# A change to a kernel

A Trainium2 kernel in raw Bass. Each change is traced through the code before it is run; then its result is given, and at the end why.

## The inputs

From the reference program:

~~~python
kernel_name = 'mk_xattn_seq_d2_seqx_r2_f3b50f'
~~~

The reference program's inputs, by name, type and shape:

~~~text
x: float32 [16, 512, 512]
ctx_1024: float32 [16, 77, 512]
mask_Bx1xSxS2_fk0: float32 [16, 1, 512, 77]
mask_1xS2_bf0: bool [1, 77]
L0_xattn_Wq: float32 [512, 512]
L0_xattn_bq: float32 [512]
L0_xattn_Wk: float32 [512, 512]
L0_xattn_bk: float32 [512]
L0_xattn_Wv: float32 [512, 512]
L0_xattn_bv: float32 [512]
L0_xattn_Wo: float32 [512, 512]
L0_xattn_bo: float32 [512]
L0_xattn_gamma: float32 [512]
L0_xattn_beta: float32 [512]
L1_xattn_m_norm_w: float32 [512]
L1_xattn_in_proj_w: float32 [512, 2320]
L1_xattn_conv_w: float32 [1280, 4]
L1_xattn_conv_b: float32 [1280]
L1_xattn_dt_bias: float32 [16]
L1_xattn_A_log: float32 [16]
L1_xattn_D_skip: float32 [16]
L1_xattn_gnorm_w: float32 [1024]
L1_xattn_out_proj_w: float32 [1024, 512]
L1_xattn_ca_ln_w: float32 [512]
L1_xattn_ca_ln_b: float32 [512]
L1_xattn_Wq: float32 [512, 512]
L1_xattn_Wk: float32 [512, 512]
L1_xattn_Wv: float32 [512, 512]
L1_xattn_Wo: float32 [512, 512]
~~~

## The kernel

This version passes the check below. Parts that the changes do not touch are left out, as marked.

~~~python
import math
from contextlib import ExitStack
import concourse.bass as bass
from concourse import mybir
F32 = mybir.dt.float32
F32R = mybir.dt.float32r
U8 = mybir.dt.uint8
ALU = mybir.AluOpType
ACT = mybir.ActivationFunctionType
AX_X = mybir.AxisListType.X
P = 128
D = 512
KT = D // P
S = 512
TQ = S // P
C = 77
H0, HD0 = 16, 32
H1, HD1 = 8, 64
HPT = P // HD0
DI = 1024
MI = DI // P
HM = 16
# ... lines 23 to 28 left out
KV_TILE = 112
SHARED = 10240
class Signal:
    def __init__(self, sem, per=1, step=1):
        self.sem = sem
# ... lines 34 to 36 left out
class Signals:
    def __init__(self, nc, prefix):
        self.nc, self.prefix, self.sems = nc, prefix, []
    def one(self, name, per=1, step=1):
        self.sems.append(self.nc.alloc_semaphore(f"{self.prefix}_{name}"))
        return Signal(self.sems[-1], per, step)
    def dma(self, name, per=1):
        return self.one(name, per, 16)
# ... lines 45 to 51 left out
    def wait_ge(self, signal, row=0, k=None):
        count = signal.count(row, k)
        if count > self.met.get(signal.sem, 0):
            self.met[signal.sem] = count
            self.engine.wait_ge(signal.sem, count)
def turns(order, lags, rows, **stages):
    for t in range(rows + max(lags.values())):
# ... lines 59 to 62 left out
        for c, left in running.items():
            assert sum(1 for _ in left) == 0, c
def mm3(e, out, w, x, start=True, stop=True):
    e.matmul(out, w[0], x[0], start=start, stop=False)
    e.matmul(out, w[0], x[1], start=False, stop=False)
    return e.matmul(out, w[1], x[0], start=False, stop=stop)
def tiles(vector, width=P):
    return vector.rearrange("(m p) -> p m", p=width)
def spread(vector, parts=P):
# ... lines 72 to 207 stand in the diff
    END = SLOTS + SQUARE + 3
    QR, PR, XR, RR, YR = 2, 2, 4, 6, 4
    with ExitStack() as ctx:
        def sb(name, shape, dt=F32):
# ... lines 212 to 217 stand in the diff
        win = shared[:, 0:KT * (2 * CONVD + HM - 2 * NS)].rearrange("p (k n) -> p k n", k=KT)
        norm = shared[:, win.shape[1] * win.shape[2]:win.shape[1] * win.shape[2] + KT]
        qt = sb("qt", [P, QR, S])
        kt = sb("kt", [P, 2, KT, C])
        v = sb("v", [C, 2, D])
        m_in, mf = sb("m_in", [C, S]), sb("mf", [C, 2, S])
        pt = sb("pt", [C, PR, HPT, S])
        rd, nr, cn = sb("rd", [P, S]), sb("nr", [P, S]), sb("cn", [P, S])
# ... lines 226 to 243 stand in the diff
        xT_loaded = [s.dma(f"xT{k}_loaded") for k in range(KT)]
        x_high, x_low = s.one("x_high"), s.one("x_low")
        keys_loaded, values_loaded = ([s.dma(f"{n}{i}_loaded") for i in range(2)] for n in ("keys", "values"))
        mask_loaded, factor = s.dma("mask_loaded"), s.one("factor")
        q_summed, q_ready, scored, masked, clipped, exped = (s.one(n) for n in ("q_summed", "q_ready", "scored", "masked", "clipped", "exped"))
        weighed, logged, guessed, corrected, inverse, divided = (s.one(n) for n in ("weighed", "logged", "guessed", "corrected", "inverse", "divided"))
        c_high, c_low, x_biased = s.one("c_high"), s.one("c_low"), s.one("x_biased")
        x_loaded, y_stored = ([s.dma(f"{n}{i}") for i in range(r)] for n, r in (("x_loaded", XR), ("y_stored", YR)))
# ... lines 252 to 254 left out
        rms_ready, rinv_log, rinv_guess, rinv_step, rinv_stored = s.one("rms_ready"), s.one("rinv_log"), s.one("rinv_guess"), s.one("rinv_step", 4), s.dma("rinv_stored")
        win_loaded, norm_loaded = s.dma("win_loaded"), s.dma("norm_loaded")
        block = ctx.enter_context(nc.Block())
        def last(b):
            return b * KT + KT - 1
        @block.tensor
        def tensor_program(e):
            w = Waiter(e)
            def score(i):
# ... lines 264 to 267 left out
                for j in range(HPT):
                    part = slice(j * HD0, (j + 1) * HD0)
                    done = e.matmul(ps[0:C, j, :], kt[part, b % 2, m, :], qt[part, i % QR, :], start=True, stop=True)
                done.then_inc(scored.sem, 1)
            def query(i):
                b, m = divmod(i, KT)
                for k in range(KT):
                    w.wait_ge(wq_low, k)
                    w.wait_ge(x_low, b * KT + k)
                    w.wait_ge(q_ready, i - 1)
                    done = mm3(e, ps[:, QUERY, :], [w_[:, k, m * P:(m + 1) * P] for w_ in wq], [x_[:, b % 2, k, :] for x_ in xs], k == 0, k == KT - 1)
                done.then_inc(q_summed.sem, 1)
            def weigh(i):
# ... lines 281 to 285 left out
                for j in range(HPT):
                    h = HPT * m + j
                    e.matmul(ps[j * HD0:(j + 1) * HD0, VALUE, :], v[:, b % 2, h * HD0:(h + 1) * HD0], pt[:, i % PR, j, :], start=True, stop=True)
                for j in range(HPT):
                    done = e.matmul(ps[j * HD0:(j + 1) * HD0, TOTAL, :], ones[:], pt[:, i % PR, j, :], start=True, stop=True)
                done.then_inc(weighed.sem, 1)
            def project(i):
                b, q = divmod(i, TQ)
                w.wait_ge(summed, i - 1)
                for k in range(KT):
                    w.wait_ge(wo_low, k)
                    w.wait_ge(c_low, b * KT + k)
                    done = mm3(e, ps[:, OUT, :], [c_[:, b % 2, k, q * P:(q + 1) * P] for c_ in cs], [w_[:, k, :] for w_ in wo], k == 0, k == KT - 1)
# ... lines 299 to 308 left out
        @block.scalar
        def scalar_program(e):
            w = Waiter(e)
            e.dma_start(bo[:], spread(a["bo0"])).then_inc(bo_loaded.sem, 16)
            e.dma_start(gamma[:], spread(a["gamma0"])).then_inc(gamma_loaded.sem, 16)
            e.dma_start(beta[:], spread(a["beta0"])).then_inc(beta_loaded.sem, 16)
# ... lines 315 to 321 stand in the diff
                w.wait_ge(weighed, i)
                w.wait_ge(inverse, i - 1)
                e.activation(rd[:], ps[:, TOTAL, :], ACT.Ln).then_inc(logged.sem, 1)
                w.wait_ge(logged, i)
                e.activation(rd[:], rd[:], ACT.Exp, scale=-1.0).then_inc(guessed.sem, 1)
# ... lines 327 to 333 stand in the diff
            def square(i):
                b, q = divmod(i, TQ)
                w.wait_ge(rms_ready, b - 1)
                w.wait_ge(shifted, i)
                w.wait_ge(squared, i - 1)
                e.activation(sq[:], y[:, i % YR, :], ACT.Square, scale=D ** -0.5, accum_out=ms[:, q:q + 1]).then_inc(squared.sem, 1)
            def root(b, v_, y_, ready, log, guess_):
                w.wait_ge(ready, b)
                e.activation(y_[:], v_[:], ACT.Ln).then_inc(log.sem, 1)
                w.wait_ge(log, b)
# ... lines 344 to 350 stand in the diff
                    guess(t - DIVIDE)
                if 0 <= t - SQUARE < SLOTS:
                    square(t - SQUARE)
                if KT + t < SLOTS:
                    split_x(KT + t)
                if t < KT:
                    w.wait_ge(wo_loaded[t])
                    e.activation(wo[0][:, t, :], raw["wo"][:, t, :], ACT.Copy, scale=1.0).then_inc(wo_high.sem, 1)
                if t < SLOTS:
# ... lines 360 to 362 left out
                    e.activation(qt[:, t % QR, :], ps[:, QUERY, :], ACT.Identity, bias=bq[:, t % KT:t % KT + 1]).then_inc(q_ready.sem, 1)
                if 0 <= t - NORM < SLOTS:
                    normalise(t - NORM)
                if 0 <= t - ROOT < SLOTS and (t - ROOT) % TQ == TQ - 1:
                    b = (t - ROOT) // TQ
                    w.wait_ge(normed, last(b - 1))
# ... lines 369 to 373 left out
                if 0 <= t - DIVIDE < SLOTS:
                    b, m = divmod(t - DIVIDE, KT)
                    w.wait_ge(divided, t - DIVIDE)
                    w.wait_ge(projected, last(b - 2))
                    e.activation(cs[0][:, b % 2, m, :], cn[:], ACT.Copy).then_inc(c_high.sem, 1)
                if 0 <= t - MASK < SLOTS:
                    i = t - MASK
                    w.wait_ge(clipped, i)
                    e.activation(pt[:, i % PR, :, :], pt[:, i % PR, :, :], ACT.Exp).then_inc(exped.sem, 1)
# ... lines 383 to 390 stand in the diff
            def mask_factor(b):
                w.wait_ge(mask_loaded, b)
                w.wait_ge(masked, last(b - 2))
                e.tensor_scalar(mf[:, b % 2, :], m_in[:], 0.5, 0.5, ALU.mult, ALU.add).then_inc(factor.sem, 1)
            def add_rest(i):
# ... lines 396 to 402 stand in the diff
                e.bn_stats(st[:, q, :], res[:, i % RR, :]).then_inc(stats.sem, 1)
                w.wait_ge(stats, i)
                w.wait_ge(shift_ready, b - 2)
                e.memset(spare[:, q:q + 1], 0.0)
                e.bn_aggr(mv[:, b % 2, q, :], st[:, q, :]).then_inc(means.sem, 1)
            def divide(i):
                w.wait_ge(guessed, i)
                w.wait_ge(divided, i - 1)
                e.tensor_tensor(nr[:], ps[:, TOTAL, :], rd[:], ALU.mult).then_inc(corrected.sem, 1)
                w.wait_ge(corrected, i)
                e.scalar_tensor_tensor(out=nr[:], in0=nr[:], scalar=2.0, in1=rd[:], op0=ALU.subtract, op1=ALU.mult).then_inc(inverse.sem, 1)
# ... lines 414 to 427 stand in the diff
                    w.wait_ge(factor, i // KT)
                    w.wait_ge(weighed, i - PR)
                    e.tensor_tensor(pt[:, i % PR, :, :], ps[0:C, 0:HPT, :], mf[:, i // KT % 2, :].unsqueeze(1).broadcast_to([C, HPT, S]), ALU.mult).then_inc(masked.sem, 1)
                if 0 <= t - DIVIDE < SLOTS:
                    divide(t - DIVIDE)
# ... lines 433 to 441 left out
        def gpsimd_program(e):
            w = Waiter(e)
            e.memset(ones[:], 1.0).then_inc(ones_set.sem, 1)
            def refine(b, v_, y_, t_, guess, step):
# ... lines 446 to 450 left out
                e.tensor_scalar(t_[:], t_[:], -0.5, 1.5, ALU.mult, ALU.add).then_inc(step.sem, 1)
                w.wait_ge(step, b, 2)
                e.tensor_tensor(y_[:], y_[:], t_[:], ALU.mult).then_inc(step.sem, 1)
            def split_x(i):
                b, k = divmod(i, KT)
                w.wait_ge(x_high, i)
                e.tensor_tensor(xs[1][:, b % 2, k, :], x_in[:, k, :], xs[0][:, b % 2, k, :].bitcast(F32), ALU.subtract).then_inc(x_low.sem, 1)
            for k in range(KT):
                split_x(k)
            for t in range(END):
                if 0 <= t - ROOT < SLOTS and (t - ROOT) % TQ == TQ - 1:
                    b = (t - ROOT) // TQ
                    w.wait_ge(means, last(b))
                    w.wait_ge(rstd_step, b - 1)
                    e.tensor_scalar(var[:], mv[:, b % 2, :, 1], EPS, None, ALU.add).then_inc(var_ready.sem, 1)
                if 0 <= t - SQUARE - 1 < SLOTS and (t - SQUARE - 1) % TQ == TQ - 1:
                    b = (t - SQUARE - 1) // TQ
                    w.wait_ge(squared, last(b))
                    w.wait_ge(rinv_step, b - 1)
                    e.tensor_scalar(rms[:], ms[:], EPS, None, ALU.add).then_inc(rms_ready.sem, 1)
                if 0 <= t - DIVIDE - 1 < SLOTS:
# ... lines 472 to 474 left out
                    e.tensor_tensor(cs[1][:, b % 2, m, :], cn[:], cs[0][:, b % 2, m, :].bitcast(F32), ALU.subtract).then_inc(c_low.sem, 1)
                if 0 <= t - NORM < SLOTS:
# ... lines 477 to 480 left out
                    e.tensor_tensor(y[:, i % YR, :], y[:, i % YR, :], gamma[:], ALU.mult).then_inc(scaled.sem, 1)
                    w.wait_ge(scaled, i)
                    e.tensor_tensor(y[:, i % YR, :], y[:, i % YR, :], beta[:], ALU.add).then_inc(shifted.sem, 1)
                if KT + t < SLOTS:
                    split_x(KT + t)
                if 0 <= t - PROJECT + 1 < SLOTS:
                    i = t - PROJECT + 1
                    w.wait_ge(x_loaded[i % XR], i // XR)
                    w.wait_ge(bo_loaded)
                    e.tensor_tensor(xb[:, i % XR, :], xb[:, i % XR, :], bo[:], ALU.add).then_inc(x_biased.sem, 1)
                if 0 <= t - ROOT < SLOTS and (t - ROOT) % TQ == TQ - 1:
                    b = (t - ROOT) // TQ
                    refine(b, var, rstd, tmp, rstd_guess, rstd_step)
                    w.wait_ge(normed, last(b - 1))
# ... lines 495 to 501 left out
        def sync_program(e):
            w = Waiter(e)
            def load_xT(i):
                b, k = divmod(i, KT)
                w.wait_ge(x_low, i - KT)
                e.dma_start(x_in[:, k, :], wide(a["xT"][b])[:, k, :]).then_inc(xT_loaded[k].sem, 16)
            def load_keys(b):
                w.wait_ge(scored, last(b - 2))
                e.dma_start(kt[:, b % 2, :, :], scratch["k0"].rearrange("m p t -> p m t")[:, :, b * C:(b + 1) * C]).then_inc(keys_loaded[b % 2].sem, 16)
                w.wait_ge(factor, b - 1)
                e.dma_start(m_in[:], a["maskT"][b]).then_inc(mask_loaded.sem, 16)
# ... lines 513 to 521 stand in the diff
                e.dma_start(raw["wo"][:, k, :], wide(a["Wo0"])[:, k, :]).then_inc(wo_loaded[k].sem, 16)
            load_values(0)
            for k in range(KT):
                load_xT(KT + k)
            for t in range(END):
                if 0 <= t - SQUARE < SLOTS:
# ... lines 528 to 530 left out
                    e.dma_start(scratch["y"][b, :, q, :], y[:, i % YR, :]).then_inc(y_stored[i % YR].sem, 16)
                if t + 2 * KT < SLOTS:
                    load_xT(t + 2 * KT)
                if t == SLOTS:
                    w.wait_ge(q_summed, last(rows - 1))
                    e.dma_start(norm, tiles(a["norm1"]), allow_slow_non_contiguous=True).then_inc(norm_loaded.sem, 16)
                    e.dma_start(win, wide(a["Win"])).then_inc(win_loaded.sem, 16)
                if 0 <= t - PROJECT + 3 < SLOTS:
# ... lines 539 to 541 left out
                    e.dma_start(xb[:, i % XR, :], a["x"][b, q * P:(q + 1) * P, :]).then_inc(x_loaded[i % XR].sem, 16)
# ... lines 543 to 547 left out
                if 0 <= t - SQUARE - 2 < SLOTS and (t - SQUARE - 2) % TQ == TQ - 1:
                    b = (t - SQUARE - 2) // TQ
                    w.wait_ge(rinv_step, b)
                    e.dma_start(scratch["rinv"][b], rinv[:]).then_inc(rinv_stored.sem, 16)
            for n in range(YR):
                w.wait_ge(y_stored[n], SLOTS // YR - 1)
# ... lines 554 to 556 left out
def mamba(nc, a, scratch, shared, rows):
    ZC, XC, BC, CC, DC = 0, DI, 2 * DI, 2 * DI + NS, 2 * DI + 2 * NS
# ... lines 559 to 561 left out
    LATE = S - P
    GR = 3
    with ExitStack() as ctx:
        def sb(name, shape, dt=F32):
            return ctx.enter_context(nc.sbuf_tensor(f"mb_{name}", shape, dt))
        sb("shared", [P, SHARED])
        wi = [sb(f"wi{h}", [P, KT, DC + HM], F32R) for h in "hl"]
        wo, gw = [sb(f"wo{h}", [P, MI, D], F32R) for h in "hl"], sb("gw", [P, MI])
# ... lines 570 to 574 left out
        d1 = sb("d1", [HM, S])
        ps = ctx.enter_context(nc.psum_tensor("mb_ps", [P, 8, 512], F32))
        s = Signals(nc, "mb")
        ctx.callback(s.clear)
        places = iter(range(0, SHARED, S))
        def part(*shape):
            n = math.prod(shape)
            start = [next(places) for _ in range(n // S)][0]
            flat = shared[:, start:start + n]
            names = " ".join("abc"[:len(shape)])
            return flat.rearrange(f"p ({names}) -> p {names}", **dict(zip("abc", shape)))
        raw = shared[:, 0:KT * (DC + HM)].rearrange("p (k n) -> p k n", k=KT)
        nw = shared[:, KT * (DC + HM):KT * (DC + HM) + KT]
        small_loaded, eyes_loaded = s.dma("small_loaded", 5), s.dma("eyes_loaded", TQ)
        dtb_loaded, am_loaded = s.dma("dtb_loaded"), s.dma("am_loaded")
        wi_high, wi_low, am_exp, am_ready = s.one("wi_high"), s.one("wi_low"), s.one("am_exp"), s.one("am_ready")
        y, ri = sb("y", [P, TQ, D]), sb("ri", [P, TQ])
        yt = [sb(f"y{h}", [P, KT, S], F32R) for h in "hl"]
        cv, xs, sz = part(2, S), part(3, S), part(3, S)
# ... lines 594 to 596 left out
        us = [sb(f"us{h}", [P, 2, S], F32R) for h in "hl"]
        bk, ct, g = sb("bk", [P, TQ, P]), sb("ct", [P, S]), sb("g", [P, S])
# ... lines 599 to 603 left out
        wo_loaded, wo_high, wo_low = [s.dma(f"wo{q}_loaded") for q in range(TQ)], s.one("wo_high"), s.one("wo_low")
# ... lines 605 to 630 left out
        with ExitStack() as c2:
            block = c2.enter_context(nc.Block())
            @block.tensor
            def tensor_program(e):
# ... lines 635 to 690 left out
                def project_out(b, m, q):
                    i = b * MI + m
                    w.wait_ge(wo_low, m)
# ... lines 694 to 769 left out
            def scalar_program(e):
# ... lines 771 to 822 left out
                for j in range(2):
                    e.dma_start(skip[j * 64:(j + 1) * 64, :], a["skip"].rearrange("(m j) -> j m", j=2)[j:j + 1, :].broadcast_to([64, MI]),
                                allow_slow_non_contiguous=True).then_inc(small_loaded.sem, 16)
# ... lines 826 to 1101 left out
def layer1(nc, a, scratch, out, rows):
# ... lines 1103 to 1105 left out
    IR, HR, NR, SR, LR = 3, 6, 2, 3, 3
    with ExitStack() as ctx:
        def sb(name, shape, dt=F32):
            return ctx.enter_context(nc.sbuf_tensor(f"l1_{name}", shape, dt))
        wq, wo = ([sb(f"{n}{h}", [P, KT, D], F32R) for h in "hl"] for n in ("wq", "wo"))
# ... lines 1111 to 1116 left out
        xt = [sb(f"x{n}", [P, 2, KT, S], F32R) for n in "hl"]
# ... lines 1118 to 1123 left out
        cs = [sb(f"c{n}", [P, 2, KT, S], F32R) for n in "hl"]
# ... lines 1125 to 1129 left out
        ps = ctx.enter_context(nc.psum_tensor("l1_ps", [P, 8, 512], F32))
        mask, lw, lb = sb("mask", [P, C], U8), sb("lw", [P, KT]), sb("lb", [P, KT])
        raw = {"wq": qt[:, 0, :, :], "wo": qt[:, 1, :, :]}
# ... lines 1133 to 1135 left out
        wq_loaded, wo_loaded = ([s.dma(f"{n}{k}_loaded") for k in range(KT)] for n in ("wq", "wo"))
        wq_high, wo_high, wq_low, wo_low = (s.one(n) for n in ("wq_high", "wo_high", "wq_low", "wo_low"))
# ... lines 1138 to 1142 left out
        rest_loaded, stored = ([s.dma(f"{n}{i}") for i in range(LR)] for n in ("rest_loaded", "stored"))
# ... lines 1144 to 1152 left out
        def last(b):
            return b * TQ + TQ - 1
        @block.tensor
        def tensor_program(e):
# ... lines 1157 to 1164 left out
            def score(i):
# ... lines 1166 to 1169 left out
                for m in range(KT):
                    for j in range(2):
                        part = slice(j * HD1, (j + 1) * HD1)
# ... lines 1173 to 1228 left out
        def scalar_program(e):
# ... lines 1230 to 1239 left out
            def root_u(b):
                w.wait_ge(h_ready, last(b - 1))
                root(b, vu, ru, vu_ready, ru_log, ru_guess)
            def root_h(b):
                w.wait_ge(normed, last(b - 1))
# ... lines 1245 to 1247 left out
            for t in range(END):
                if 0 <= t - TURN < SLOTS:
# ... lines 1250 to 1252 left out
                    w.wait_ge(q_summed, last(b - 2))
                    e.activation(xt[0][:, b % 2, :, q * P:(q + 1) * P], ps[:, XN, :].rearrange("p (k t) -> p k t", k=KT), ACT.Copy).then_inc(xt_high.sem, 1)
                if 0 <= t - SPREAD < SLOTS:
                    i = t - SPREAD
                    b, q = divmod(i, TQ)
                    for j in range(2):
                        w.wait_ge(p_turned, 2 * i + j)
                        w.wait_ge(valued, last(b - 2))
                        e.activation(pt[:, b % 2, j, :, q * P:(q + 1) * P], ps[0:C, PT + j, :].rearrange("c (m t) -> c m t", m=KT), ACT.Copy).then_inc(p_ready.sem, 1)
# ... lines 1262 to 1272 left out
                if 0 <= t - NORM < SLOTS:
# ... lines 1274 to 1277 left out
                    e.activation(xn[:, i % NR, :], h[:, i % HR, :], ACT.Identity, bias=shift[:, q:q + 1], scale=rstd[:, q:q + 1]).then_inc(normed.sem, 1)
                if t < SLOTS and t % TQ == TQ - 1:
                    root_h(t // TQ)
                if t < KT:
                    w.wait_ge(wq_loaded[t])
                    e.activation(wq[0][:, t, :], raw["wq"][:, t, :], ACT.Copy, scale=lw[:, t:t + 1]).then_inc(wq_high.sem, 1)
                if KT <= t < 2 * KT:
                    w.wait_ge(wo_loaded[t - KT])
                    e.activation(wo[0][:, t - KT, :], raw["wo"][:, t - KT, :], ACT.Copy, scale=1.0).then_inc(wo_high.sem, 1)
                if 0 <= t - QUERY < SLOTS:
# ... lines 1288 to 1290 left out
                    w.wait_ge(scored, last(b - 2))
                    w.wait_ge(wo_low if b % 2 else wq_low, KT - 1)
                    e.activation(qt[:, b % 2, m, :], ps[:, QU, :], ACT.Identity, bias=qb[:, m:m + 1]).then_inc(q_ready.sem, 1)
                if 0 <= t - VALUE < SLOTS:
# ... lines 1295 to 1297 left out
                    w.wait_ge(projected, last(b - 2))
                    e.activation(cs[0][:, b % 2, m, :], ps[:, VA, :], ACT.Copy).then_inc(c_high.sem, 1)
        @block.vector
        def vector_program(e):
            w = Waiter(e)
            def refine(b, v_, y_, t_, guess, step):
# ... lines 1304 to 1308 left out
                e.tensor_scalar(t_[:], t_[:], -0.5, 1.5, ALU.mult, ALU.add).then_inc(step.sem, 1)
                w.wait_ge(step, b, 2)
                e.tensor_tensor(y_[:], y_[:], t_[:], ALU.mult).then_inc(step.sem, 1)
            def mean_square(b):
                w.wait_ge(ss_loaded, b)
                w.wait_ge(ru_step, b - 1)
                e.tensor_scalar(vu[:], ss[:], 1.0 / DI, EPS, ALU.mult, ALU.add).then_inc(vu_ready.sem, 1)
# ... lines 1316 to 1322 left out
            e.tensor_scalar(keep[:], neg[:], -1.0, 1.0, ALU.mult, ALU.add).then_inc(keep_ready.sem, 1)
            w.wait_ge(keep_ready)
            e.tensor_scalar(neg[:], neg[:], MASKED, None, ALU.mult).then_inc(neg_ready.sem, 1)
            for t in range(END):
# ... lines 1327 to 1333 left out
                if 0 <= t - PROJECT - 1 < SLOTS:
# ... lines 1335 to 1337 left out
                    w.wait_ge(stored[i % LR], i // LR - 1)
                    e.tensor_tensor(ot[:, i % LR, :], ps[:, OU, :], rest[:, i % LR, :], ALU.add).then_inc(out_ready.sem, 1)
                if 0 <= t - SCORE < SLOTS:
# ... lines 1341 to 1345 left out
                    e.tensor_tensor(sc[:, r, :, :, :], ps[:, SC:SC + 2, 0:KT * C].rearrange("p a (m c) -> p a m c", m=KT),
                                    neg[:].unsqueeze(1).unsqueeze(1).broadcast_to([P, 2, KT, C]), ALU.add).then_inc(biased.sem, 1)
# ... lines 1348 to 1352 left out
                if 0 <= t - TURN < SLOTS:
# ... lines 1354 to 1357 left out
                    e.tensor_tensor(xt[1][:, b % 2, :, cols], ps[:, XN, :].rearrange("p (k t) -> p k t", k=KT),
                                    xt[0][:, b % 2, :, cols].bitcast(F32), ALU.subtract).then_inc(xt_low.sem, 1)
                if t < SLOTS:
# ... lines 1361 to 1367 left out
                    e.scalar_tensor_tensor(out=h[:, i % HR, :], in0=o_in[:, i % IR, :], scalar=ru[:, q:q + 1], in1=y_in[:, i % IR, :],
                                           op0=ALU.mult, op1=ALU.add).then_inc(h_ready.sem, 1)
# ... lines 1370 to 1375 left out
                    if q == TQ - 1:
                        w.wait_ge(means, i)
                        w.wait_ge(rstd_step, b - 1)
                        e.tensor_scalar(var[:], mv[:, :, 1], EPS, None, ALU.add).then_inc(var_ready.sem, 1)
                    if q == 2 and b + 1 < rows:
                        mean_square(b + 1)
                if t < KT:
                    w.wait_ge(wq_high, t)
                    e.scalar_tensor_tensor(out=wq[1][:, t, :], in0=raw["wq"][:, t, :], scalar=lw[:, t:t + 1], in1=wq[0][:, t, :].bitcast(F32),
                                           op0=ALU.mult, op1=ALU.subtract).then_inc(wq_low.sem, 1)
# ... lines 1386 to 1388 left out
                if KT <= t < 2 * KT:
                    k = t - KT
                    w.wait_ge(wo_high, k)
                    e.scalar_tensor_tensor(out=wo[1][:, k, :], in0=raw["wo"][:, k, :], scalar=1.0, in1=wo[0][:, k, :].bitcast(F32),
                                           op0=ALU.mult, op1=ALU.subtract).then_inc(wo_low.sem, 1)
# ... lines 1394 to 1398 left out
                if 0 <= t - VALUE < SLOTS:
# ... lines 1400 to 1402 left out
                    e.tensor_tensor(cs[1][:, b % 2, m, :], ps[:, VA, :], cs[0][:, b % 2, m, :].bitcast(F32), ALU.subtract).then_inc(c_low.sem, 1)
        @block.gpsimd
        def gpsimd_program(e):
            w = Waiter(e)
            def keep_keys(b):
                w.wait_ge(keep_ready)
                w.wait_ge(keys_loaded, b)
                w.wait_ge(scored, last(b - 2))
                e.tensor_tensor(km[:, b % 2, :, :], kt[:], keep[:].unsqueeze(1).broadcast_to([P, KT, C]), ALU.mult).then_inc(keys_kept.sem, 1)
            keep_keys(0)
            for t in range(END):
                if 0 <= t - SCORE - 1 < SLOTS:
                    i = t - SCORE - 1
                    w.wait_ge(inverse, i)
                    e.tensor_tensor(sc[:, i % SR, :, :, :], sc[:, i % SR, :, :, :],
                                    rs[:, i % SR, :, :].unsqueeze(3).broadcast_to([P, 2, KT, C]), ALU.mult).then_inc(weighted.sem, 1)
# ... lines 1419 to 1421 left out
        def sync_program(e):
            w = Waiter(e)
            def load(i):
                b, q = divmod(i, TQ)
                w.wait_ge(h_ready, i - IR)
                e.dma_start(o_in[:, i % IR, :], scratch["o"][b, :, q, :]).then_inc(o_loaded[i % IR].sem, 16)
                e.dma_start(y_in[:, i % IR, :], scratch["y"][b, :, q, :]).then_inc(y_loaded[i % IR].sem, 16)
            def load_squares(b):
                w.wait_ge(vu_ready, b - 1)
                e.dma_start(ss[:], scratch["ssq"][b]).then_inc(ss_loaded.sem, 16)
            def load_keys(b):
                w.wait_ge(keys_kept, b - 1)
                e.dma_start(kt[:], scratch["k1"].rearrange("m p t -> p m t")[:, :, b * C:(b + 1) * C]).then_inc(keys_loaded.sem, 16)
            def load_values(b):
                w.wait_ge(valued, last(b - 2))
                e.dma_start(v[:, b % 2, :], scratch["v1"][b * C:(b + 1) * C, :]).then_inc(values_loaded[b % 2].sem, 16)
            load_squares(0)
            for i in range(IR):
                load(i)
            for k in range(KT):
                e.dma_start(raw["wq"][:, k, :], wide(a["Wq1"])[:, k, :]).then_inc(wq_loaded[k].sem, 16)
            e.dma_start(eye[:], a["eye"]).then_inc(eye_loaded.sem, 16)
            for k in range(KT):
                e.dma_start(raw["wo"][:, k, :], wide(a["Wo1"])[:, k, :]).then_inc(wo_loaded[k].sem, 16)
            load_keys(0)
            load_values(0)
            for t in range(END):
                if t % TQ == 0 and t // TQ + 1 < rows:
                    load_squares(t // TQ + 1)
                if t < SLOTS:
                    b, q = divmod(t, TQ)
                    w.wait_ge(h_ready, t)
                    e.dma_start(scratch["h"][b, :, q, :], h[:, t % HR, :]).then_inc(h_stored[t % HR].sem, 16)
                if t + IR < SLOTS:
                    load(t + IR)
                if 0 <= t - PROJECT + 2 < SLOTS:
# ... lines 1458 to 1461 left out
                    e.dma_start(rest[:, i % LR, :], scratch["h"][b, :, q, :]).then_inc(rest_loaded[i % LR].sem, 16)
                if 0 <= t - PROJECT - 1 < SLOTS:
# ... lines 1464 to 1466 left out
                    e.dma_start(out[b, q * P:(q + 1) * P, :], ot[:, i % LR, :]).then_inc(stored[i % LR].sem, 16)
# ... lines 1468 to 1471 left out
            for n in range(LR):
                w.wait_ge(stored[n], (SLOTS - 1 - n) // LR)
def build(nc, a, out):
    rows = a["x"].shape[0]
    tokens = a["ctxT"].shape[1]
# ... lines 1477 to 1483 stand in the diff
    mamba(nc, a, scratch, shared, rows)
    layer1(nc, a, scratch, out, rows)
def kernel(**inputs):
    import numpy as np
    from concourse import bacc
    from concourse.bass_utils import run_bass_kernel_spmd
    get = lambda n: np.asarray(inputs[n])
    l0, l1 = (lambda n: get(f"L0_xattn_{n}")), (lambda n: get(f"L1_xattn_{n}"))
    ctx = get("ctx_1024")
    arrays = {
        "x": get("x"), "xT": get("x").transpose(0, 2, 1), "ctxT": ctx.transpose(2, 0, 1).reshape(ctx.shape[2], -1),
        "maskT": get("mask_Bx1xSxS2_fk0")[:, 0].transpose(0, 2, 1), "kmask": get("mask_1xS2_bf0"),
        "Wq0": l0("Wq"), "bq0": l0("bq"), "Wk0": l0("Wk"), "bk0": l0("bk"), "Wv0": l0("Wv"), "bv0": l0("bv"),
# ... lines 1497 to 1499 left out
        "lnw": l1("ca_ln_w"), "lnb": l1("ca_ln_b"), "Wq1": l1("Wq"), "Wk1": l1("Wk"), "Wv1": l1("Wv"), "Wo1": l1("Wo"),
# ... lines 1501 to 1504 left out
    for name, array in arrays.items():
        maps[f"in_{name}"] = np.ascontiguousarray(array)
        args[name] = nc.dram_tensor(f"in_{name}", array.shape, mybir.dt.from_np(array.dtype), kind="ExternalInput").ap()
    out = nc.dram_tensor("out", get("x").shape, F32, kind="ExternalOutput").ap()
    build(nc, args, out)
    return run_bass_kernel_spmd(nc, [maps], core_ids=[0]).results[0]["out"]
~~~

## The check

Each version is built for the chip and then run in the instruction-level simulator with its race detector on. The run must end, and the outputs must be finite and agree with the reference within bounds. A version can fail by a data race, a semaphore race, a deadlock, NaN or inf, wrong values, a read of memory that it has not written, or a refusal by the build. The simulator fills memory that was never written with NaN and refuses most reads of bytes that still belong to an earlier tile.

## Change 1, to the kernel above

~~~diff
--- before.py
+++ after.py
@@ -72,136 +72,164 @@
     return vector.rearrange("(a n) -> a n", a=1).broadcast_to([parts, vector.shape[0]])
 def wide(matrix):
     return matrix.rearrange("(k p) n -> p k n", p=P)
-def keys_values(nc, a, scratch):
+def keys_values(nc, a, scratch, first_x, first_wq):
     with ExitStack() as ctx:
         def sb(name, shape, dt=F32):
             return ctx.enter_context(nc.sbuf_tensor(f"kv_{name}", shape, dt))
-        rows = a["ctxT"].shape[1] // KV_TILE
-        wk = [sb(f"wk{l}", [P, KT, D]) for l in range(2)]
-        wv_raw = [sb(f"wv{l}", [P, KT, D]) for l in range(2)]
-        wv = [[sb(f"wv{l}{h}", [P, KT, D], F32R) for h in "hl"] for l in range(2)]
+        T = a["ctxT"].shape[1]
+        VT = [slice(n, min(n + P, T)) for n in range(0, T, P)]
+        KB = [slice(n, min(n + 416, T)) for n in range(0, T, 416)]
+        NV, NK = len(VT), KT * len(KB)
+        VBANKS, KBANKS, RING = 6, 2, 4
+        KEYS = [(m, n) for m in range(KT) for n in range(len(KB))]
+        names = ("wv0", "wk0", "wv1", "wk1")
+        raw = {n: sb(f"{n}", [P, KT, D]) for n in names}
+        x_in, xs = sb("x_in", [P, KT, T]), [sb(f"x{h}", [P, KT, T], F32R) for h in "hl"]
+        ws = {n: [sb(f"{n}{h}", [P, KT, D], F32R) for h in "hl"] for n in names}
         bk, bv = sb("bk", [P, KT]), sb("bv", [P, D])
-        x_in, x_f = sb("x_in", [P, KT, KV_TILE]), sb("x_f", [P, KT, KV_TILE])
-        x_s = [sb(f"x_{h}", [P, KT, KV_TILE], F32R) for h in "hl"]
-        k0s, k1s = sb("k0s", [P, KT, KV_TILE]), sb("k1s", [P, KT, KV_TILE])
-        v_s = [sb(f"v{l}", [KV_TILE, D]) for l in range(2)]
+        ks, vs = sb("ks", [P, RING, 416]), sb("vs", [P, RING, D])
         ps = ctx.enter_context(nc.psum_tensor("kv_ps", [P, 8, 512], F32))
         s = Signals(nc, "kv")
         ctx.callback(s.clear)
-        x_loaded = s.dma("x_loaded")
-        wv_loaded = [[s.dma(f"wv{l}{k}_loaded") for k in range(KT)] for l in range(2)]
-        wk_loaded = [s.dma(f"wk{l}_loaded") for l in range(2)]
+        x_loaded = [s.dma(f"x{k}_loaded") for k in range(KT)]
+        w_loaded = {n: [s.dma(f"{n}{k}_loaded") for k in range(KT)] for n in names}
         bk_loaded, bv_loaded = s.dma("bk_loaded"), s.dma("bv_loaded")
-        wv_high, wv_low = s.one("wv_high", 2 * KT), s.one("wv_low", 2 * KT)
-        x_high, x_low, x_copied = s.one("x_high"), s.one("x_low"), s.one("x_copied")
-        v_summed, k_summed = [s.one(f"v{l}_summed") for l in range(2)], [s.one(f"k{l}_summed") for l in range(2)]
-        v_ready = [s.one(f"v{l}_ready") for l in range(2)]
-        k0_ready, k1_ready = s.one("k0_ready"), s.one("k1_ready")
-        k0_stored, k1_stored = s.dma("k0_stored"), s.dma("k1_stored")
-        v_stored = [s.dma(f"v{l}_stored") for l in range(2)]
+        x_high, x_low = s.one("x_high"), s.one("x_low")
+        w_high, w_low = ({n: s.one(f"{n}_{part}") for n in names} for part in ("high", "low"))
+        v_summed, v_ready, k_summed, k_ready = (s.one(n) for n in ("v_summed", "v_ready", "k_summed", "k_ready"))
+        v_stored, k_stored = ([s.dma(f"{n}{i}_stored") for i in range(RING)] for n in "vk")
+        first_loaded = s.dma("first_loaded", 2 * KT)
         block = ctx.enter_context(nc.Block())
-        def columns(b):
-            return slice(b * KV_TILE, (b + 1) * KV_TILE)
         @block.tensor
         def tensor_program(e):
             w = Waiter(e)
-            for b in range(rows):
-                for l in range(2):
-                    for k in range(KT):
-                        w.wait_ge(x_low, b)
-                        w.wait_ge(wv_low, 0, l * KT + k)
-                        w.wait_ge(v_ready[l], b - 1)
-                        last = mm3(e, ps[0:KV_TILE, l, :], [x_s[0][:, k, :], x_s[1][:, k, :]],
-                                   [wv[l][0][:, k, :], wv[l][1][:, k, :]], k == 0, k == KT - 1)
-                    last.then_inc(v_summed[l].sem, 1)
-                for l in range(2):
-                    w.wait_ge(x_copied, b)
-                    w.wait_ge(wk_loaded[l])
-                    w.wait_ge(k1_ready if l else k0_ready, b - 1)
-                    for m in range(KT):
-                        for k in range(KT):
-                            last = e.matmul(ps[:, 2 + l, m * KV_TILE:(m + 1) * KV_TILE],
-                                            wk[l][:, k, m * P:(m + 1) * P], x_f[:, k, :], start=(k == 0), stop=(k == KT - 1))
-                    last.then_inc(k_summed[l].sem, 1)
+            def values(l, i, k):
+                j = l * NV + i
+                tokens = VT[i]
+                w.wait_ge(x_low, k)
+                w.wait_ge(w_low[f"wv{l}"], k)
+                w.wait_ge(v_ready, j - VBANKS)
+                done = mm3(e, ps[0:tokens.stop - tokens.start, j % VBANKS, :], [x_[:, k, tokens] for x_ in xs], [w_[:, k, :] for w_ in ws[f"wv{l}"]], k == 0, k == KT - 1)
+                if k == KT - 1:
+                    done.then_inc(v_summed.sem, 1)
+            def keys(l, i):
+                j = l * NK + i
+                m, n = KEYS[i]
+                tokens = KB[n]
+                for k in range(KT):
+                    w.wait_ge(x_low, k)
+                    w.wait_ge(w_low[f"wk{l}"], k)
+                    w.wait_ge(k_ready, j - KBANKS)
+                    done = mm3(e, ps[:, VBANKS + j % KBANKS, 0:tokens.stop - tokens.start], [w_[:, k, m * P:(m + 1) * P] for w_ in ws[f"wk{l}"]],
+                               [x_[:, k, tokens] for x_ in xs], k == 0, k == KT - 1)
+                done.then_inc(k_summed.sem, 1)
+            for k in range(KT):
+                for i in range(VBANKS):
+                    values(0, i, k)
+            for i in range(NK):
+                keys(0, i)
+            for l, i in [(0, i) for i in range(VBANKS, NV)] + [(1, i) for i in range(NV)]:
+                for k in range(KT):
+                    values(l, i, k)
+            for i in range(NK):
+                keys(1, i)
         @block.scalar
         def scalar_program(e):
             w = Waiter(e)
-            for l in range(2):
-                for k in range(KT):
-                    w.wait_ge(wv_loaded[l][k])
-                    e.activation(wv[l][0][:, k, :], wv_raw[l][:, k, :], ACT.Copy).then_inc(wv_high.sem, 1)
-            def split(b):
-                w.wait_ge(x_loaded, b)
-                w.wait_ge(v_summed[1], b - 1)
-                e.activation(x_s[0][:], x_in[:], ACT.Copy).then_inc(x_high.sem, 1)
-            for t in range(rows + 1):
-                if t < rows:
-                    split(t)
-                b = t - 1
-                if b < 0:
-                    continue
-                w.wait_ge(v_summed[1], b)
-                w.wait_ge(v_stored[1], b - 1)
-                e.activation(v_s[1][:], ps[0:KV_TILE, 1, :], ACT.Copy).then_inc(v_ready[1].sem, 1)
-                w.wait_ge(k_summed[1], b)
-                w.wait_ge(k1_stored, b - 1)
-                e.activation(k1s[:], ps[:, 3, 0:KT * KV_TILE].rearrange("p (m t) -> p m t", m=KT), ACT.Copy).then_inc(k1_ready.sem, 1)
+            def split_w(n, k):
+                w.wait_ge(w_loaded[n][k])
+                e.activation(ws[n][0][:, k, :], raw[n][:, k, :], ACT.Copy).then_inc(w_high[n].sem, 1)
+            def finish_keys(l, i):
+                j = l * NK + i
+                m, n = KEYS[i]
+                width = KB[n].stop - KB[n].start
+                w.wait_ge(k_summed, j)
+                w.wait_ge(k_stored[j % RING], j // RING - 1)
+                if l:
+                    e.activation(ks[:, j % RING, 0:width], ps[:, VBANKS + j % KBANKS, 0:width], ACT.Copy).then_inc(k_ready.sem, 1)
+                else:
+                    w.wait_ge(bk_loaded)
+                    e.activation(ks[:, j % RING, 0:width], ps[:, VBANKS + j % KBANKS, 0:width], ACT.Identity, bias=bk[:, m:m + 1]).then_inc(k_ready.sem, 1)
+            for k in range(KT):
+                w.wait_ge(x_loaded[k])
+                e.activation(xs[0][:, k, :], x_in[:, k, :], ACT.Copy).then_inc(x_high.sem, 1)
+                split_w("wv0", k)
+            for k in range(KT):
+                split_w("wk0", k)
+            for i in range(NK):
+                if i in (3, 6):
+                    for k in range(KT):
+                        split_w(names[i // 3 + 1], k)
+                finish_keys(0, i)
+            for i in range(NK):
+                finish_keys(1, i)
         @block.vector
         def vector_program(e):
             w = Waiter(e)
-            for l in range(2):
+            def split_w(n, k):
+                w.wait_ge(w_high[n], k)
+                e.tensor_tensor(ws[n][1][:, k, :], raw[n][:, k, :], ws[n][0][:, k, :].bitcast(F32), ALU.subtract).then_inc(w_low[n].sem, 1)
+            def finish_values(l, i):
+                j = l * NV + i
+                width = VT[i].stop - VT[i].start
+                w.wait_ge(v_summed, j)
+                w.wait_ge(v_stored[j % RING], j // RING - 1)
+                if l:
+                    e.tensor_copy(vs[0:width, j % RING, :], ps[0:width, j % VBANKS, :]).then_inc(v_ready.sem, 1)
+                else:
+                    w.wait_ge(bv_loaded)
+                    e.tensor_tensor(vs[0:width, j % RING, :], ps[0:width, j % VBANKS, :], bv[0:width, :], ALU.add).then_inc(v_ready.sem, 1)
+            for k in range(KT):
+                w.wait_ge(x_high, k)
+                e.tensor_tensor(xs[1][:, k, :], x_in[:, k, :], xs[0][:, k, :].bitcast(F32), ALU.subtract).then_inc(x_low.sem, 1)
+                split_w("wv0", k)
+            for k in range(KT):
+                split_w("wk0", k)
+            for i in range(VBANKS):
+                finish_values(0, i)
+            for n in ("wv1", "wk1"):
                 for k in range(KT):
-                    w.wait_ge(wv_loaded[l][k])
-                    w.wait_ge(wv_high, 0, l * KT + k)
-                    e.scalar_tensor_tensor(out=wv[l][1][:, k, :], in0=wv_raw[l][:, k, :], scalar=1.0, in1=wv[l][0][:, k, :].bitcast(F32),
-                                           op0=ALU.mult, op1=ALU.subtract).then_inc(wv_low.sem, 1)
-            for t in range(rows + 1):
-                if t < rows:
-                    w.wait_ge(x_high, t)
-                    e.tensor_tensor(x_s[1][:], x_in[:], x_s[0][:].bitcast(F32), ALU.subtract).then_inc(x_low.sem, 1)
-                b = t - 1
-                if b >= 0:
-                    w.wait_ge(v_summed[0], b)
-                    w.wait_ge(bv_loaded)
-                    w.wait_ge(v_stored[0], b - 1)
-                    e.tensor_tensor(v_s[0][:], ps[0:KV_TILE, 0, :], bv[0:KV_TILE, :], ALU.add).then_inc(v_ready[0].sem, 1)
-                    w.wait_ge(k_summed[0], b)
-                    w.wait_ge(bk_loaded)
-                    w.wait_ge(k0_stored, b - 1)
-                    e.tensor_tensor(k0s[:], ps[:, 2, 0:KT * KV_TILE].rearrange("p (m t) -> p m t", m=KT),
-                                    bk[:].unsqueeze(2).broadcast_to([P, KT, KV_TILE]), ALU.add).then_inc(k0_ready.sem, 1)
-                if t < rows:
-                    w.wait_ge(x_loaded, t)
-                    w.wait_ge(k_summed[1], t - 1)
-                    e.tensor_copy(x_f[:], x_in[:]).then_inc(x_copied.sem, 1)
+                    split_w(n, k)
+            for l, i in [(0, i) for i in range(VBANKS, NV)] + [(1, i) for i in range(NV)]:
+                finish_values(l, i)
         @block.sync
         def sync_program(e):
             w = Waiter(e)
-            def load(b):
-                w.wait_ge(x_copied, b - 1)
-                w.wait_ge(x_low, b - 1)
-                e.dma_start(x_in[:], a["ctxT"].rearrange("(k p) t -> p k t", p=P)[:, :, columns(b)]).then_inc(x_loaded.sem, 16)
-            load(0)
-            for l in range(2):
+            def store_values(l, i):
+                j = l * NV + i
+                w.wait_ge(v_ready, j)
+                e.dma_start(scratch[f"v{l}"][VT[i], :], vs[0:VT[i].stop - VT[i].start, j % RING, :]).then_inc(v_stored[j % RING].sem, 16)
+            def store_keys(l, i):
+                j = l * NK + i
+                m, n = KEYS[i]
+                w.wait_ge(k_ready, j)
+                e.dma_start(scratch[f"k{l}"][m, :, KB[n]], ks[:, j % RING, 0:KB[n].stop - KB[n].start]).then_inc(k_stored[j % RING].sem, 16)
+            for k in range(KT):
+                e.dma_start(x_in[:, k, :], a["ctxT"].rearrange("(k p) t -> p k t", p=P)[:, k, :]).then_inc(x_loaded[k].sem, 16)
+                e.dma_start(raw["wv0"][:, k, :], wide(a["Wv0"])[:, k, :]).then_inc(w_loaded["wv0"][k].sem, 16)
+            for n in names[1:]:
                 for k in range(KT):
-                    e.dma_start(wv_raw[l][:, k, :], wide(a[f"Wv{l}"])[:, k, :]).then_inc(wv_loaded[l][k].sem, 16)
-            for l in range(2):
-                e.dma_start(wk[l][:], wide(a[f"Wk{l}"])).then_inc(wk_loaded[l].sem, 16)
-            e.dma_start(bk[:], tiles(a["bk0"]), allow_slow_non_contiguous=True).then_inc(bk_loaded.sem, 16)
-            e.dma_start(bv[:], spread(a["bv0"])).then_inc(bv_loaded.sem, 16)
-            for t in range(1, rows + 1):
-                if t < rows:
-                    load(t)
-                b = t - 1
-                w.wait_ge(k0_ready, b)
-                e.dma_start(scratch["k0"].rearrange("m p t -> p m t")[:, :, columns(b)], k0s[:]).then_inc(k0_stored.sem, 16)
-                w.wait_ge(k1_ready, b)
-                e.dma_start(scratch["k1"].rearrange("m p t -> p m t")[:, :, columns(b)], k1s[:]).then_inc(k1_stored.sem, 16)
-                for l in range(2):
-                    w.wait_ge(v_ready[l], b)
-                    e.dma_start(scratch[f"v{l}"][columns(b), :], v_s[l][:]).then_inc(v_stored[l].sem, 16)
-            for stored in (k0_stored, k1_stored, *v_stored):
-                w.wait_ge(stored, rows - 1)
+                    e.dma_start(raw[n][:, k, :], wide(a[f"W{n[1:]}"])[:, k, :]).then_inc(w_loaded[n][k].sem, 16)
+                if n == "wk0":
+                    e.dma_start(bk[:], tiles(a["bk0"]), allow_slow_non_contiguous=True).then_inc(bk_loaded.sem, 16)
+                    e.dma_start(bv[:], spread(a["bv0"])).then_inc(bv_loaded.sem, 16)
+            for i in range(VBANKS):
+                store_values(0, i)
+            for i in range(NK):
+                store_keys(0, i)
+            w.wait_ge(w_low["wv0"], KT - 1)
+            w.wait_ge(x_low, KT - 1)
+            for k in range(KT):
+                e.dma_start(first_x[:, k, :], wide(a["xT"][0])[:, k, :]).then_inc(first_loaded.sem, 16)
+                e.dma_start(first_wq[:, k, :], wide(a["Wq0"])[:, k, :]).then_inc(first_loaded.sem, 16)
+            for l, i in [(0, i) for i in range(VBANKS, NV)] + [(1, i) for i in range(NV)]:
+                store_values(l, i)
+            for i in range(NK):
+                store_keys(1, i)
+            w.wait_ge(first_loaded)
+            for n, stored in ((2 * NV, v_stored), (2 * NK, k_stored)):
+                for r in range(RING):
+                    w.wait_ge(stored[r], (n - 1 - r) // RING)
 def layer0(nc, a, scratch, shared, rows):
     SLOTS = rows * KT
     MASK, WEIGH, DIVIDE, PROJECT, ROOT, NORM, SQUARE = 1, 2, 3, 7, 8, 12, 13
@@ -212,6 +240,7 @@
             return ctx.enter_context(nc.sbuf_tensor(f"l0_{name}", shape, dt))
         x_in = sb("x_in", [P, KT, S])
         xs = [sb(f"x{h}", [P, 2, KT, S], F32R) for h in "hl"]
+        y = sb("y", [P, YR, D])
         wq, wo = ([sb(f"{n}{h}", [P, KT, D], F32R) for h in "hl"] for n in ("wq", "wo"))
         bq, bo, gamma, beta = sb("bq", [P, KT]), sb("bo", [P, D]), sb("gamma", [P, D]), sb("beta", [P, D])
         ones = sb("ones", [C, HD0])
@@ -226,18 +255,17 @@
         cs = [sb(f"c{h}", [P, 2, KT, S], F32R) for h in "hl"]
         xb = sb("xb", [P, XR, D])
         res = sb("res", [P, RR, D])
-        y = sb("y", [P, YR, D])
         sq = sb("sq", [P, D])
         st, mv = sb("st", [P, TQ, 6]), sb("mv", [P, 2, TQ, 2])
         var, rstd, tmp, shift = sb("var", [P, TQ]), sb("rstd", [P, TQ]), sb("tmp", [P, TQ]), sb("shift", [P, TQ])
         ms, rms, rinv, tmp2 = sb("ms", [P, TQ]), sb("rms", [P, TQ]), sb("rinv", [P, TQ]), sb("tmp2", [P, TQ])
         spare = sb("spare", [1, TQ])
         ps = ctx.enter_context(nc.psum_tensor("l0_ps", [P, 8, 512], F32))
-        raw = {"wq": res, "wo": y}
+        raw = {"wq": y, "wo": res}
         QUERY, VALUE, TOTAL, OUT = 4, 5, 6, 7
         s = Signals(nc, "l0")
         ctx.callback(s.clear)
-        wq_loaded, wo_loaded = ([s.dma(f"{n}{k}_loaded") for k in range(KT)] for n in ("wq", "wo"))
+        wo_loaded = [s.dma(f"wo{k}_loaded") for k in range(KT)]
         wq_high, wo_high, wq_low, wo_low = (s.one(n) for n in ("wq_high", "wo_high", "wq_low", "wo_low"))
         bq_loaded, bo_loaded, gamma_loaded, beta_loaded = (s.dma(n) for n in ("bq_loaded", "bo_loaded", "gamma_loaded", "beta_loaded"))
         bq_scaled, ones_set = s.one("bq_scaled"), s.one("ones_set")
@@ -315,7 +343,7 @@
             e.preload_act_table_set("natural_log_exp_and_others")
             def split_x(i):
                 b, k = divmod(i, KT)
-                w.wait_ge(xT_loaded[k], b)
+                w.wait_ge(xT_loaded[k], b - 1)
                 w.wait_ge(q_summed, last(b - 2))
                 e.activation(xs[0][:, b % 2, k, :], x_in[:, k, :], ACT.Copy).then_inc(x_high.sem, 1)
             def guess(i):
@@ -327,7 +355,7 @@
             def normalise(i):
                 b, q = divmod(i, TQ)
                 w.wait_ge(shift_ready, b)
-                w.wait_ge(wo_low, KT - 1)
+                w.wait_ge(wq_low, KT - 1)
                 w.wait_ge(y_stored[i % YR], i // YR - 1)
                 w.wait_ge(squared, i - YR)
                 e.activation(y[:, i % YR, :], res[:, i % RR, :], ACT.Identity, bias=shift[:, q:q + 1], scale=rstd[:, q:q + 1]).then_inc(normed.sem, 1)
@@ -344,7 +372,6 @@
                 e.activation(y_[:], y_[:], ACT.Exp, scale=-0.5).then_inc(guess_.sem, 1)
             for k in range(KT):
                 split_x(k)
-                w.wait_ge(wq_loaded[k])
                 e.activation(wq[0][:, k, :], raw["wq"][:, k, :], ACT.Copy, scale=HD0 ** -0.5).then_inc(wq_high.sem, 1)
             for t in range(END):
                 if 0 <= t - DIVIDE < SLOTS:
@@ -383,8 +410,7 @@
         @block.vector
         def vector_program(e):
             w = Waiter(e)
-            def split_weight(name, k, whole, loaded, high, low, scale):
-                w.wait_ge(loaded[k])
+            def split_weight(name, k, whole, high, low, scale):
                 w.wait_ge(high, k)
                 e.scalar_tensor_tensor(out=whole[1][:, k, :], in0=raw[name][:, k, :], scalar=scale, in1=whole[0][:, k, :].bitcast(F32),
                                        op0=ALU.mult, op1=ALU.subtract).then_inc(low.sem, 1)
@@ -396,7 +422,7 @@
                 b, q = divmod(i, TQ)
                 w.wait_ge(projected, i)
                 w.wait_ge(x_biased, i)
-                w.wait_ge(wq_low, KT - 1)
+                w.wait_ge(wo_low, KT - 1)
                 w.wait_ge(normed, i - RR)
                 e.tensor_tensor(res[:, i % RR, :], ps[:, OUT, :], xb[:, i % XR, :], ALU.add).then_inc(summed.sem, 1)
                 w.wait_ge(summed, i)
@@ -414,14 +440,14 @@
                 w.wait_ge(inverse, i)
                 w.wait_ge(c_low, i - 1)
                 e.scalar_tensor_tensor(out=cn[:], in0=ps[:, VALUE, :], scalar=-1.0, in1=nr[:], op0=ALU.mult, op1=ALU.mult).then_inc(divided.sem, 1)
+            for k in range(KT):
+                split_weight("wq", k, wq, wq_high, wq_low, HD0 ** -0.5)
             w.wait_ge(bq_loaded)
             e.tensor_scalar(bq[:], bq[:], HD0 ** -0.5, None, ALU.mult).then_inc(bq_scaled.sem, 1)
-            for k in range(KT):
-                split_weight("wq", k, wq, wq_loaded, wq_high, wq_low, HD0 ** -0.5)
             mask_factor(0)
             for t in range(END):
                 if t < KT:
-                    split_weight("wo", t, wo, wo_loaded, wo_high, wo_low, 1.0)
+                    split_weight("wo", t, wo, wo_high, wo_low, 1.0)
                 if 0 <= t - MASK < SLOTS:
                     i = t - MASK
                     w.wait_ge(scored, i)
@@ -513,9 +539,6 @@
             def load_values(b):
                 w.wait_ge(weighed, last(b - 2))
                 e.dma_start(v[:, b % 2, :], scratch["v0"][b * C:(b + 1) * C, :]).then_inc(values_loaded[b % 2].sem, 16)
-            for k in range(KT):
-                load_xT(k)
-                e.dma_start(raw["wq"][:, k, :], wide(a["Wq0"])[:, k, :]).then_inc(wq_loaded[k].sem, 16)
             e.dma_start(bq[:], tiles(a["bq0"]), allow_slow_non_contiguous=True).then_inc(bq_loaded.sem, 16)
             load_keys(0)
             for k in range(KT):
@@ -1477,7 +1500,9 @@
     shapes = {"k0": [KT, P, tokens], "k1": [KT, P, tokens], "v0": [tokens, D], "v1": [tokens, D],
               "y": [rows, P, TQ, D], "o": [rows, P, TQ, D], "h": [rows, P, TQ, D], "decay": [rows, HM, S], "prefix": [rows, HM, S], "rinv": [rows, P, TQ], "ssq": [rows, P, TQ]}
     scratch = {n: nc.dram_tensor(f"scratch_{n}", s, F32).ap() for n, s in shapes.items()}
-    keys_values(nc, a, scratch)
+    with ExitStack() as ctx:
+        first_x, _, first_wq = (ctx.enter_context(nc.sbuf_tensor(f"first_{n}", [P, k, S], F32)) for n, k in (("x", KT), ("parts", 4 * KT), ("wq", KT)))
+    keys_values(nc, a, scratch, first_x, first_wq)
     with nc.sbuf_tensor("shared", [P, SHARED], F32) as shared:
         pass
     layer0(nc, a, scratch, shared, rows)
~~~

### Trace

1. Hunks in order.
- `keys_values` is rewritten. It gains `first_x` and `first_wq`, whole-width `x_in`/`xs` of T columns, four `raw` weights, four `ws` pairs, rings `ks` and `vs` of 4, PSUM banks 0-5 for values and 6-7 for keys, and semaphores per chunk and per ring slot.
- `layer0` allocations: `y` moves up to follow `xs`, `raw` becomes `{"wq": y, "wo": res}`, and `wq_loaded` is gone.
- Scalar: `split_x` waits `xT_loaded[k], b - 1`, `normalise` waits `wq_low`, and the `wq_loaded` wait is removed.
- Vector: `split_weight` loses its loaded wait, `add_rest` waits `wo_low`, and the wq split now stands before the `bq` scaling.
- Sync: the loads of xT row 0 and of Wq0 are removed.
- `build`: three tensors `first_*` are allocated and freed before `keys_values`.

2. T. The old code tiles T by 112 and T is rows*77, so rows is a multiple of 16. The printed input shapes give 16 rows. With 16, T=1232: VT has 10 tiles (the last 1152..1232, 80 wide), KB has 3 (416, 416, 400), and NK=12. The constants `i in (3, 6)` give `names[2]`=wv1 and `names[3]`=wk1, both legal.

3. Space in kv per partition. Raw takes 32768, `x_in` 4*1232*4=19712, `xs` 39424, `ws` 65536, bk and bv 2064, `ks` 6656 and `vs` 8192. The sum is 174352, against about 212992. It fits for 16 rows.

4. Where do the `first_*` bytes lie? `first_x` is [P,4,512], bytes 0..8192. `first_parts` is [P,16,512], 8192..40960. `first_wq` is 40960..49152. In layer0, `x_in` takes 0..8192, the two `xs` of 16384 each take 8192..40960, and `y` of 4*512*4 takes 40960..49152. Nothing is allocated before `x_in`: the diff shows it directly after `def sb`. The addresses coincide exactly, [k, :] against [k, :], as KT=YR=4.

5. Do these bytes collide inside kv? Raw wv0 is 0..8192, so `first_x` lands on it. `x_in` is 32768..52480, so `first_wq` lands inside it. The readers of raw wv0 are scalar (then `w_high`) and vector (after `w_high`, then `w_low`). The readers of `x_in` are scalar, then vector after `x_high`. Sync does `w.wait_ge(w_low["wv0"], KT - 1)` and `w.wait_ge(x_low, KT - 1)`, four increments each, before the first of the eight DMAs. The original load DMAs are ordered too, because scalar waited on them. PE reads only `xs` and `ws`, from 52480 upward. No overlap stays unordered.

6. Have the eight transfers landed when layer0 reads? `first_loaded` has per=2*KT=8 with step 16. `w.wait_ge(first_loaded)` is taken as the whole count, 128; `Signal.count` is left out, but mamba's `s.dma("small_loaded", 5)` is declared the same way. Eight DMAs add 128, and only the full count is awaited, which is what the Trainium skill's DMA page asks for. The end of the block then separates the layers, exactly where the scratch stores also need it.

7. PE in kv. First trips: k=0, i=0..5 writes banks 0..5 with start, then k=1..3 accumulates. Each bank has one open group, so clearing written-bits per bank (the skill's PSUM page) hurts no other group. At k=3 each gives `v_summed`, in order of j. Keys j=0,1 use banks 6,7; j=2 waits `k_ready` row 0. Value j=6 goes to bank 0 after `v_ready` row 0. Last: j=19 to bank 1 after j=13. Vector reads only the value banks, scalar only the key banks. Widths 416 and 400 fit 512 fp32. Every bank reuse is covered.

8. Operands. Values: stationary `xs` slice [128,128 or 80], moving `ws` [128,512], output `ps[0:80]` at the last tile. Keys: stationary w columns m*128, moving tokens; the output partition is the feature, and the bias `bk[:, m:m + 1]` matches `tiles`. `scratch["k0"][m, :, KB[n]]` is [128,416], which matches `ks`. `mm3` gives hh+hl+lh for both; only the low-low product is dropped. For `n="wk0"`, `f"W{n[1:]}"` is "Wk0". Nothing is illegal or misplaced.

9. Could the kv queues lock? Sync stores values 0..5, then keys 0..11, then the first loads. Value j=4 on vector needs `v_stored[0]` at 16, given by store 0. Scalar key j=4 needs key store 0, which follows only values 0..5; those depend on PE, x, wv0, and vector's wk0 split, whose inputs scalar makes before any `finish_keys`. Vector then waits for wv1's high part, produced at scalar i=3 after keys 0..2, and wk1's at i=6 after keys 0..5; PE issues all 12 keys with no need of vector's later work. j=10 on vector waits for the store of j=6, which sync reaches after the first loads, themselves waiting on long-finished counts. Keys j=12 waits `k_stored[0]` row 2, the store of j=8, already issued. No cycle appears.

10. Final kv waits: n=20, r=0 gives row 4, five stores (0,4,8,12,16). r=3 gives row 4 (3,7,11,15,19). n=24, r=3 gives row 5, six stores. Each count can be reached and covers the last store. A ring slot never has two stores in flight, since its refill waits for the earlier store.

11. layer0 xT counts. Row 0 has b-1=-1, so nothing is waited. Row 1 wants 16, the first actual DMA, `load_xT(KT + k)`. That DMA waits `x_low` row k, after scalar and gpsimd have read row 0. Row 15 wants 240, and fifteen loads run. An off-by-one was the worry; the removed load and the changed row match.

12. Raw wq now in `y`. Readers: scalar at k, vector after `wq_high`. The first writer of `y` is `normalise`, which waits `wq_low, KT - 1`. Raw wo is in `res[:, 0:4]`, loaded by sync under `wo_loaded`; scalar waits it, and vector follows through `wo_high`. The first writer of `res` is `add_rest`, which waits `wo_low, KT - 1`. The swapped waits match the swapped homes. `shared` is 40960 bytes, so the late `win` load cannot reach `y` at 40960.

13. Does moving `bq` after the wq split lock vector? It waits `wq_high` 1..4, which scalar gives from resident data before its t loop. No `bq` is needed there.

14. Semaphores in kv grow from about 30 to 45, and layer0 drops 4. Whether `clear` also frees them is in lines left out. One further point is that layer0 reads bytes through handles `x_in` and `y` that were written through `first_x` and `first_wq`. The bytes are written, and address-based tracking sees no gap.

15. Weighing: no fault was found. The riskiest access is the DMA of `first_wq` into live kv `x_in`, with `y` read unwaited in layer0. It is closed by `w.wait_ge(x_low, KT - 1)` before and `w.wait_ge(first_loaded)` after. What remains is a semaphore budget out of sight. The forecast is a pass.

Verdict before the run: it passes the check (chance of passing: 86 in 100).

### Result

The version read memory that it had not written, or went out of bounds.

~~~text
RuntimeError: Attempt to read data for sbuf tensor l0_x_in (id: 29) accessed memory that's potentially conflicting with
  - first_x (line 1504, 
~~~

## Trying a fix

The message, cut after "(line 1504, ", refuses a read through `l0_x_in` (id 29) of bytes conflicting with `first_x`, the tensor made in `build`. `keys_values` fills row 0 by `e.dma_start(first_x[:, k, :], ...)`. Change 1 removes layer0's own row 0 loads, so `split_x(0)` reads `x_in[:, k, :]`, another tensor at the same address, never written yet. Equal addresses do not transfer ownership. Most reads of bytes must go through the tensor that wrote them, as `win` and mamba's `raw` both use `shared`. `raw = {"wq": y, ...}` repeats the slip: `first_wq` writes, `l0_y` reads. A repair can hand both tensors to layer0. Using `first_x` for every row keeps later loads and reads on one tensor; `sb("x_in", ...)` stays as reservation, like mamba's `sb("shared", ...)`.

~~~diff
--- before.py
+++ after.py
@@ -231,5 +231,5 @@
                 for r in range(RING):
                     w.wait_ge(stored[r], (n - 1 - r) // RING)
-def layer0(nc, a, scratch, shared, rows):
+def layer0(nc, a, scratch, shared, rows, first_x, first_wq):
     SLOTS = rows * KT
     MASK, WEIGH, DIVIDE, PROJECT, ROOT, NORM, SQUARE = 1, 2, 3, 7, 8, 12, 13
@@ -239,5 +239,6 @@
         def sb(name, shape, dt=F32):
             return ctx.enter_context(nc.sbuf_tensor(f"l0_{name}", shape, dt))
-        x_in = sb("x_in", [P, KT, S])
+        sb("x_in", [P, KT, S])
+        x_in = first_x
         xs = [sb(f"x{h}", [P, 2, KT, S], F32R) for h in "hl"]
         y = sb("y", [P, YR, D])
@@ -262,5 +263,5 @@
         spare = sb("spare", [1, TQ])
         ps = ctx.enter_context(nc.psum_tensor("l0_ps", [P, 8, 512], F32))
-        raw = {"wq": y, "wo": res}
+        raw = {"wq": first_wq, "wo": res}
         QUERY, VALUE, TOTAL, OUT = 4, 5, 6, 7
         s = Signals(nc, "l0")
@@ -1506,5 +1507,5 @@
     with nc.sbuf_tensor("shared", [P, SHARED], F32) as shared:
         pass
-    layer0(nc, a, scratch, shared, rows)
+    layer0(nc, a, scratch, shared, rows, first_x, first_wq)
     mamba(nc, a, scratch, shared, rows)
     layer1(nc, a, scratch, out, rows)
~~~

Row 0 and raw Wq0 are now read through the tensors their DMAs wrote, and later xT rows are written and read through `first_x` alone. The space total and semaphore counts stay the same. `y` is fully rewritten by `normalise` through `l0_y`, after `wq_low`, before any read. The remaining risks are a left-out line that uses `x_in` otherwise, or a later fault hidden by this early stop; the precedent of `shared` makes a pass likely. Chance of passing: 88 in 100.

The patched version passed the check.

The run confirms that reading row 0 and Wq0 through `first_x` and `first_wq` satisfies the check. By the code it moves no byte and adds no wait, so it only quiets the check; the patched version was not run on a chip. The early loads and swapped homes stay, so nothing is given up. The `raw["wq"]` hunk was never run alone, so the run does not prove it necessary.

## Why change 1 failed

The rule comes from the stated check: most reads of bytes that still belong to an earlier tensor are refused, even where the address agrees. Before the change, sync filled row 0 by `load_xT(k)` into `x_in` and Wq0 into `raw["wq"]`, so each was read through the tensor that its load had written.

By the code only the checker objects. `first_x` spans bytes 0 to 8192 and `first_wq` 40960 to 49152, exactly where `x_in` and `y` lie, and `w.wait_ge(first_loaded)` precedes the end of the block. The repair satisfies the check rather than curing a hardware fault. A chip run: not run.

The trace in hindsight. Step 14 went wrong: "The bytes are written, and address-based tracking sees no gap." It named the exact hazard, then assumed that the checker tracks addresses alone, although the check says that it "refuses most reads of bytes that still belong to an earlier tile". Step 4's address arithmetic proves only what the memory holds, and step 12 treated `y` as a valid name for Wq0 on that basis. Step 15 then wrongly reported no fault and ranked the overlap with kv's `x_in` as the riskiest access, when the riskiest was the read through a new handle.

The printed code showed the safe form: `mamba` reserves the space with one tensor and reads through the handle passed in. The change passed `first_x` to `keys_values` only, so `layer0` could not name it. For 16 rows the counts in steps 2, 3, 10 and 11 hold on recount; the 128 of step 6 rests on the left-out `Signal.count`.

To carry over. When a change prefetches data into SBUF for a later phase, check that every read of the prefetched bytes there goes through the tensor that they were written through; for most reads, equal addresses and a full semaphore wait do not satisfy this simulator.
